# A change to a kernel

A Trainium2 kernel in Tile. Each change is traced through the code before it is run; then its result is given, and at the end why.

## The inputs

From the reference program:

~~~python
kernel_name = 'mk_hybrid_d1_jaxref_r8_484a71'
~~~

The reference program's inputs, by name, type and shape:

~~~text
L0_attn_a_x: float32 [4, 256, 512]
L0_attn_a_w_attn: float32 [1536, 512]
L0_attn_a_w_proj: float32 [512, 512]
L0_attn_a_adapter_wte: float32 [10, 512]
L0_attn_a_gating: float32 [1]
L0_attn_b_in_proj_w: float32 [18560, 512]
L0_attn_b_conv_w: float32 [10240, 1, 4]
L0_attn_b_conv_b: float32 [10240]
L0_attn_b_dt_bias: float32 [128]
L0_attn_b_A_log: float32 [128]
L0_attn_b_D: float32 [128]
L0_attn_b_norm_w: float32 [8192]
L0_attn_b_out_w: float32 [512, 8192]
L0_ffn_weight: float32 [512, 512]
L0_ffn_bias: float32 [512]
L0_ffn_centroids: float32 [64, 512]
L0_ffn_assignments: int32 [512]
~~~

## The kernel

This version passes the check below. Parts that the changes do not touch are left out, as marked.

~~~python
from contextlib import ExitStack
import numpy as np
import concourse.bass as bass
import concourse.tile as tile
from concourse import mybir
from concourse._compat import with_exitstack
F32 = mybir.dt.float32
F32R = mybir.dt.float32r
BF16 = mybir.dt.bfloat16
I32 = mybir.dt.int32
U32 = mybir.dt.uint32
AF = mybir.ActivationFunctionType
ALU = mybir.AluOpType
AX = mybir.AxisListType
PSUM = bass.MemoryType.PSUM
DRAM = bass.MemoryType.DRAM
P = 128
B, L, C = 4, 256, 512
NT = B * L
TT = NT // P
Q = 64
KC = C // P
NH, HD = 32, 16
NA = 10
H, PD, N, G = 128, 64, 128, 8
INTER = H * PD
NB = INTER // P
GB = NB // G
# ... lines 29 to 38 stand in the diff
NCOL = _at
NCOL_KEEP = COLS["ident"][1]
NCOL_ATTN = COLS["bdv"][1]
def constants():
    c = np.zeros((P, NCOL), np.float32)
    def put(name, v):
# ... lines 45 to 51 stand in the diff
        / np.float32(10000.0) ** (np.arange(0, HD, 2, dtype=np.float32) / np.float32(HD))
    ).astype(np.float32)
    angle = np.outer(np.arange(L, dtype=np.float32), theta).astype(np.float32)
    cos, sin = np.cos(angle), np.sin(angle)
    table = np.stack([np.concatenate([cos, cos], 1), np.concatenate([-sin, sin], 1)], 1)
    table = np.stack([table * np.float32(0.25), table], 1).astype(np.float32)
    put("rot", table.reshape(2, P, -1).transpose(1, 0, 2).reshape(P, -1))
    put("bdk", (r[:, None] // NA == np.arange(2)[None, :]).astype(np.float32))
    put("bdv", (np.arange(80)[:, None] // NA == r[None, :] // HD).astype(np.float32))
    put("idx", r[:, None].astype(np.float32))
    return c
@with_exitstack
def hybrid_kernel(
    ctx: ExitStack,
    tc: tile.TileContext,
    x_in, cst, wq, wk, wv, wte, wproj, gating,
    win, wdt, wout, nw, cw, cb, dskip, dtb, alog,
    ffw, ffb, asg, out,
):
    nc = tc.nc
    load = nc.sync.dma_start
# ... lines 73 to 76 left out
    ident = con.bitcast(F32)
# ... lines 78 to 83 left out
    def split(hl, v, engine=nc.vector):
        nc.scalar.copy(hl[0], v)
        engine.tensor_tensor(hl[1], v, hl[0].bitcast(F32), ALU.subtract)
    def mm3(o, ls, rs, first=True, last=True):
# ... lines 88 to 99 left out
    class Norm:
# ... lines 101 to 107 left out
        def root(self, a, b):
            r = self.rstd[:, a:b]
            ins = nc.scalar.activation(r, self.mv[:, a:b, 1], AF.Sqrt, bias=eps)
            nc.vector.reciprocal(r, r)
            return ins.ins
# ... lines 113 to 120 left out
        def scale(self, t, xn):
# ... lines 122 to 125 left out
        def turn(self, xn, tr, xs):
            for k in range(KC):
                nc.tensor.transpose(tr[:, k, :], xn[:, k * P : (k + 1) * P], ident)
            split(xs, tr)
        def turned(self, t, xn, tr, xs):
            self.scale(t, xn)
            self.turn(xn, tr, xs)
    class Feed:
        def __init__(self, name, w1, p2):
# ... lines 135 to 139 left out
            idx = t("i", [NCL, 1])
# ... lines 141 to 149 left out
        def weights(self, k, engine=nc.vector):
# ... lines 151 to 153 left out
        def tile(self, t, xs, halves):
            for j in range(2):
                self.products(xs, j, halves[j])
            self.chosen(t, halves)
# ... lines 158 to 160 left out
        def chosen(self, t, halves):
            p2 = self.p2
# ... lines 163 to 191 left out
    def attention(later):
        with ExitStack() as es:
            inner = ExitStack()
            pool = lambda name, bufs, **kw: es.enter_context(tc.tile_pool(name=name, bufs=bufs, **kw))
            w1 = pool("a_w", 1)
            p1 = pool("a1", 1)
            p2 = pool("a2", 2)
            p3 = pool("a3", 3)
            ps = pool("a_m", 3, space=PSUM)
# ... lines 201 to 204 left out
            rot = col("rot").rearrange("p (c f s d) -> p c f s d", c=2, f=2, s=2)
# ... lines 206 to 219 left out
            def normed(norm, t):
                xn = p1.tile([P, C], F32, name="axn", tag="axn")
                tr = ps.tile([P, KC, P], F32, name="tr", tag="m")
# ... lines 223 to 225 left out
            def projected(xs, w, where):
                pq = where[0].tile([P, C], F32, name="pq", tag=where[1])
                mm3(pq, [[v[:, k, :] for v in xs] for k in range(KC)],
                    [[v[:, k, :] for v in w] for k in range(KC)])
                return pq
# ... lines 231 to 264 left out
            AW = 8 * NA
# ... lines 266 to 361 left out
            def scores(b, u):
                qT, kT = turned_[b, u // 2]
                rs = state[b]["rs"]
                es_ = [p2.tile([P, 4, (c + 1) * P], F32, name=f"e{c}", tag=f"e{c}") for c in range(2)]
                made, tops = [], []
                for c in (1, 0):
                    n = (c + 1) * P
                    pair = [ps_s.tile([P, 2, n], F32, name="sc", tag="sc") for _ in range(2)]
                    for j in range(2):
                        blk = (u % 2) * 2 + j
                        for pr in range(2):
                            rows = slice(64 * pr, 64 * pr + 64)
                            nc.tensor.matmul(
                                pair[pr][:, j, :], qT[rows, blk, c * P : (c + 1) * P],
                                kT[rows, blk, :n], start=(j == 0), stop=False,
                            )
                    made += [(c, pr, sc) for pr, sc in enumerate(pair)]
                for c, pr, sc in made:
                    n = (c + 1) * P
                    nc.tensor.matmul(
                        sc[:, :, n - P :], identb, negb.unsqueeze(1).to_broadcast([P, 2, P]),
                        start=False, stop=True,
                    )
                    nm = p3.tile([P, 2], F32, name="nmx", tag="nmx", bufs=4)
                    nc.vector.tensor_reduce(nm, sc, AX.X, ALU.max, negate=True)
                    tops.append(nm)
                yield
                for (c, pr, sc), nm in zip(made, tops):
                    for j in range(2):
                        h = 4 * u + 2 * j + pr
                        nc.scalar.activation(
                            es_[c][:, 2 * j + pr, :], sc[:, j, :], AF.Exp,
                            bias=nm[:, j : j + 1], accum_out=rs[:, c, h : h + 1],
                        )
                all_es[8 * b + u] = es_
                yield
            def turn(es_):
                e0, e1 = (
                    p2.tile([P, 4, (2 - c) * P], F32, name=f"eT{c}", tag=f"eT{c}") for c in range(2)
                )
                for src, k, dst in (
                    (es_[0], 0, e0[:, :, :P]), (es_[1], 0, e0[:, :, P:]), (es_[1], 1, e1)
                ):
                    pt = ps.tile([P, 4, P], F32, name="ptr", tag="m")
                    for j in range(4):
                        nc.tensor.transpose(pt[:, j, :], src[:, j, k * P : (k + 1) * P], ident)
                    nc.scalar.copy(dst, pt) if src is es_[0] else nc.vector.tensor_copy(dst, pt)
                return e0, e1
            def weigh(b, u, eT):
                v = vs[b % 2]
                py = ps_y.tile([P, L], F32, name="py", tag="py")
                for j in range(4):
                    h = 4 * u + j
                    nc.tensor.matmul(
                        py[32 * j : 32 * j + 32, :], v[:, 0, h * HD : h * HD + 32], eT[0][:, j, :],
                        start=True, stop=False,
                    )
                for j in range(4):
                    h = 4 * u + j
                    nc.tensor.matmul(
                        py[32 * j : 32 * j + 32, P:], v[:, 1, h * HD : h * HD + 32], eT[1][:, j, :],
                        start=False, stop=True,
                    )
                ys = p2.tile([P, L], F32, name="ys")
                nc.vector.tensor_copy(ys, py)
                return ys
# ... lines 428 to 473 left out
            def closed(b, ks):
# ... lines 475 to 479 left out
                for k in ks:
                    y = st["y"][:, :, k * P : (k + 1) * P]
                    tr = ps.tile([P, L], F32, name="try2", tag="m")
# ... lines 483 to 490 left out
            def projected_out(b, c):
                po = ps.tile([P, C], F32, name="po", tag="m")
                cs = slice(c * P, (c + 1) * P)
# ... lines 494 to 496 left out
            def finished(b, c, po):
                t = 2 * b + c
                ins = nc.vector.tensor_tensor(x[:, t, :], x[:, t, :], po, ALU.add)
# ... lines 500 to 513 left out
            cs = p2.tile([P, NH, HD], F32, name="cs", tag="t1").rearrange("p h d -> p (h d)")
# ... lines 515 to 534 left out
            nc.gpsimd.tensor_copy(negb, col("neg"))
# ... lines 536 to 559 left out
            first = prepared(0)
# ... lines 561 to 573 left out
            with tc.manual_schedule(engines={nc.tensor.engine}):
                for i in range(n):
# ... lines 576 to 581 left out
                    scoring = scores(b, u)
# ... lines 583 to 619 left out
                    if i == 23:
                        inner.close()
                        feed = Feed("f", *(
                            later.enter_context(
                                tc.tile_pool(name=f"f{v}", bufs=v, side="right", reuse_waits="tile")
# ... lines 625 to 651 left out
                pos = [projected_out(b, c) for c in range(2)]
# ... lines 653 to 658 left out
                def turned_late(t):
                    tr = ps.tile([P, KC, P], F32, name="tr", tag="m")
# ... lines 661 to 665 left out
                halves = {t: [ps_s.tile([P, FH], F32, name="pd", tag="sc") for _ in range(2)] for t in xns}
# ... lines 667 to 673 left out
    def mixer(feed, later):
        with ExitStack() as es, ExitStack() as inner:
            pool = lambda name, bufs, **kw: es.enter_context(tc.tile_pool(name=name, bufs=bufs, **kw))
            inside = lambda name, bufs, **kw: inner.enter_context(tc.tile_pool(name=name, bufs=bufs, **kw))
            freed = {"reuse_waits": "tile"}
            w0 = pool("m0", 1, **freed)
            nw_s = w0.tile([P, NB], F32, name="nw_s")
            rg_s = [w0.tile([P, TT], F32, name=f"rg{i}") for i in range(2)]
            po_ = pool("mo", 2, **freed)
            ps = pool("m_m", 2, space=PSUM, **freed)
            w1 = inside("m1", 1, **freed)
            pw = inside("mw", 3, **freed)
            es_y, es_p = ExitStack(), ExitStack()
            ps_y = es_y.enter_context(tc.tile_pool(name="m_y", bufs=1, space=PSUM, side="right", **freed))
            ps_p = es_p.enter_context(tc.tile_pool(name="m_p", bufs=2, space=PSUM, **freed))
            NW = win.shape[0]
            raws, pieces = {}, {}
            xs = [w1.tile([P, KC, NT], F32R, name=f"mx{i}") for i in range(2)]
            def fetch(i):
                if i < NW and i not in raws:
                    raws[i] = pw.tile([P, KC, P], F32, name="wr", tag="wr", bufs=3)
                    load(raws[i], win[i])
            def prepare(i):
                for n in range(i, i + 3):
# ... lines 698 to 704 stand in the diff
            wdt_s = pw.tile([P, KC, P], F32, name="wdt_s", tag="wr", bufs=3)
# ... lines 706 to 713 stand in the diff
            prepare(1)
            cw_s = w1.tile([P, NB + 2 * G, 4], F32, name="cw_s")
            load(cw_s, cw)
# ... lines 717 to 723 stand in the diff
            feed.select(
                ps.tile([NCL, P], F32, name="cnt", tag="m"),
                ps_y.tile([P, B * L], F32, name="msk", tag="pyy")[:, :C],
            )
            first = [ps_p.tile([P, NT], F32, name="pp", tag="pp") for _ in range(2)]
            xns = {}
            def normalised(p):
                quarter = lambda j, n: project((wd, pieces[0])[j], first[j], slice(n * L, (n + 1) * L))
                if p > 0:
                    quarter(0, p - 1)
                if p < B:
                    for t in (2 * p, 2 * p + 1):
                        tr = ps.tile([P, KC, P], F32, name="tr", tag="m")
                        mnorm.turn(xns.pop(t), tr, [v[:, :, t * P : (t + 1) * P] for v in xs])
                if p > 0:
                    quarter(1, p - 1)
            for p in range(B):
                pin = {"pin": tc.keep_in_program_order} if p else {}
                ts = (2 * p, 2 * p + 1)
                if p == 0:
                    pin = {"pin": tc.keep_in_program_order}
# ... lines 745 to 747 left out
                    for t in ts:
# ... lines 749 to 752 left out
                        warmed(ps.tile([P, C], F32, name="warm", tag="m"), [x[:, t, :]])
                else:
                    for t in ts:
                        feed.take(t, **pin)
                    for t in ts:
                        mnorm.stats(t, **pin)
                    mnorm.root(2 * p, 2 * p + 2)
                    mnorm.shift(2 * p, 2 * p + 2)
                if p:
                    normalised(p - 1)
                for t in ts:
                    xns[t] = po_.tile([P, C], F32, name="mxn", tag="wo0", bufs=GB)
                    mnorm.scale_there(t, xns[t])
            normalised(B - 1)
            normalised(B)
            later.close()
            p2 = inside("m2", 2, **freed)
            cumd = dram.tile([H, NT], F32, name="cumd")
            col_t = w1.tile([P, H, TT], F32, name="col_t")
# ... lines 772 to 778 stand in the diff
            dtile = lambda n, j: [
                po_.tile([P, 512], F32, name=f"{n}{i}", tag=f"wo{j}", bufs=GB) for i in range(2)
            ]
            vs, es2, lgs, ss = dtile("dv", 0), dtile("de", 0), dtile("dl", 1), dtile("dsr", 1)
            for v, e, h in zip(vs, es2, hs):
                nc.scalar.activation(v, pp[:, h], AF.Identity, bias=dtb_s)
                nc.vector.scalar_tensor_tensor(e, v, -1.0, v, ALU.mult, ALU.min)
            for e in es2:
                nc.scalar.activation(e, e, AF.Exp)
            for e, lg in zip(es2, lgs):
                nc.scalar.activation(lg, e, AF.Ln, bias=ones[:, 0:1])
            for s, e in zip(ss, es2):
                nc.vector.tensor_scalar(s, e, 1.0 / 3.0, -0.5, ALU.mult, ALU.add)
                nc.vector.tensor_tensor(s, s, e, ALU.mult)
                nc.vector.scalar_tensor_tensor(s, s, 1.0, e, ALU.add, ALU.mult)
            pair = lambda v: v.rearrange("p (k u i) -> p k u i", u=2, i=Q)
            das, natural = dtile("dda", 1), dtile("dc", 0)
            dts, cums = (p2.tile([P, NT], F32, name=n, tag="x2", bufs=2) for n in ("ddt", "dcum"))
            suf = po_.tile([P, 512], F32, name="dsuf", tag="wo1", bufs=GB)
            for u, (s, e, lg, v, da, nat, h) in enumerate(zip(ss, es2, lgs, vs, das, natural, hs)):
# ... lines 799 to 801 left out
                apart = lambda t: t.rearrange("p (k i) -> p k i", i=Q)
# ... lines 803 to 813 left out
            for j in range(2):
                qs = slice(j * 4, j * 4 + 4)
                tr = ps.tile([P, 4, P], F32, name="trd", tag="m")
                for c in range(4):
                    nc.tensor.transpose(tr[:, c, :], cums[:, (4 * j + c) * P : (4 * j + c + 1) * P], ident)
                nc.scalar.copy(col_t[:, :, qs].rearrange("p h c -> p c h"), tr)
                tr = ps.tile([P, 2, P], F32, name="trs", tag="m")
                for c in range(2):
                    nc.tensor.transpose(tr[:, c, :], suf[:, (2 * j + c) * P : (2 * j + c + 1) * P], ident)
                nc.scalar.copy(end_t[:, :, j * 2 : j * 2 + 2].rearrange("p h c -> p c h"), tr)
                tr = ps.tile([P, 4, P], F32, name="trd", tag="m")
                for c in range(4):
                    nc.tensor.transpose(tr[:, c, :], dts[:, (4 * j + c) * P : (4 * j + c + 1) * P], ident)
                nc.scalar.activation(dt_t[:, qs, :], tr, AF.Relu)
            def piece(v, j, c, k=0, n=None):
                at, step = 4 * c + j * 7 + k * (1 + 2 * j), 1 + 2 * j
                n = 4 - c - k if n is None else n
                return v[:, at : at + (n - 1) * step + 1 : step, :]
            def pieces_of(v, at, step, n, pair):
# ... lines 833 to 843 stand in the diff
                )
                av = acc.rearrange("p (b t) -> p b t", b=B)
                pv = pp.rearrange("p (b t) -> p b t", b=B)
                for tap in range(3):
                    d = 3 - tap
                    nc.vector.scalar_tensor_tensor(
# ... lines 850 to 870 stand in the diff
                                o = (2 * u + j) * L + c * Q
                                nc.tensor.matmul(
# ... lines 873 to 934 stand in the diff
                    for c in range(4):
                        for u in range(2):
                            us = slice(u * Q, (u + 1) * Q)
                            for hh in range(2):
                                d = slice(hh * PD, (hh + 1) * PD)
                                nc.tensor.matmul(
                                    py[d, u, j * L + c * Q : (j + 1) * L].rearrange("p (k i) -> p k i", i=Q),
                                    xd[us, 4 * j + c, d], piece(es2[hh], j, c)[us],
# ... lines 943 to 999 stand in the diff
                mm3(po, [[v[:, k % 4, :] for v in hl] for k in ks], [wos[g][k] for k in ks],
                    half == 0, half == 1)
            def scaled(g, t, po):
                nc.vector.scalar_tensor_tensor(
                    x[:, t, :], po, rgs[g][:, t : t + 1], x[:, t, :], ALU.mult, ALU.add
                )
# ... lines 1006 to 1099 stand in the diff
            f1, f2 = pool("f1", 1, **freed), pool("f2", 2, **freed)
            feed = Feed("g", f1, f2)
            for k in range(KC):
                feed.weights(k)
            ov = out.rearrange("(t p) c -> p t c", p=P)
            turned_ = {}
            def fed(t):
                where = (ps_o, "po") if t == TT - 1 else (ps_d, "pd")
                feed.tile(
                    t, turned_.pop(t), [where[0].tile([P, FH], F32, name="pd", tag=where[1]) for _ in range(2)]
# ... lines 1110 to 1116 stand in the diff
                feed.norm.stats(t)
                rooted = feed.norm.root(t, t + 1)
                with tc.issue_after(rooted) if t == TT - 1 else ExitStack():
                    for n in range(*{TT - 2: (0, 0), TT - 1: (t - 2, t)}.get(t, (max(0, t - 1), t))):
                        fed(n)
                xn = f2.tile([P, C], F32, name="gxn", tag="gxn")
                tr = ps.tile([P, KC, P], F32, name="tr", tag="m")
                turned_[t] = [f2.tile([P, KC, P], F32R, name=f"gxs{j}", tag=f"gxs{j}", bufs=3) for j in range(2)]
                feed.norm.turned(t, xn, tr, turned_[t])
            primed(AF.Exp)
            fed(TT - 1)
            feed.select(ps.tile([NCL, P], F32, name="cnt", tag="m"), ps.tile([P, C], F32, name="msk", tag="m"))
            for t in range(TT):
                feed.take(t)
                load(ov[:, t, :], x[:, t, :])
    later = ExitStack()
    mixer(attention(later), later)
def arrange(inputs):
    f = {k[3:]: np.asarray(v) for k, v in inputs.items()}
    def turned(w):
        return np.ascontiguousarray(w.T.reshape(-1, P, w.shape[0]).transpose(1, 0, 2))
    wa = f["attn_a_w_attn"]
    wte = np.tile(f["attn_a_adapter_wte"], (8, 1))
    wi = f["attn_b_in_proj_w"]
    order = [2 * NB, 2 * NB + G]
# ... lines 1142 to 1151 stand in the diff
    cw = f["attn_b_conv_w"].reshape(-1, P, 4).transpose(1, 0, 2)
    a = {
        "x": f["attn_a_x"].reshape(NT, C),
        "cst": constants(),
        "wq": turned(wa[:C]),
        "wk": turned(wa[C : 2 * C]),
        "wv": turned(wa[2 * C :]),
        "wte": turned(wte),
        "wproj": turned(f["attn_a_w_proj"]),
        "gating": f["attn_a_gating"].reshape(1, 1),
        "win": win,
        "wdt": turned(wi[(2 * NB + 2 * G) * P :]),
        "wout": wo,
        "nw": f["attn_b_norm_w"].reshape(NB, P).T,
        "cw": cw,
        "cb": f["attn_b_conv_b"].reshape(-1, P).T,
        "dskip": np.repeat(f["attn_b_D"], PD).reshape(NB, P).T,
        "dtb": f["attn_b_dt_bias"].reshape(H, 1),
        "alog": f["attn_b_A_log"].reshape(H, 1),
        "ffw": turned(np.concatenate([f["ffn_centroids"], f["ffn_weight"]])).reshape(P, KC, 2, FH),
# ... lines 1172 to 1175 left out
def kernel(**inputs):
# ... lines 1177 to 1180 left out
    for name, a in arrange(inputs).items():
        arrays[f"in_{name}_dram"] = a
        args.append(
            nc.dram_tensor(
# ... lines 1185 to 1187 left out
    args.append(nc.dram_tensor("out_0_dram", (NT, C), F32, kind="ExternalOutput").ap())
# ... lines 1189 to 1192 left out
~~~

## The check

Each version is built for the chip and then run in the instruction-level simulator with its race detector on. The run must end, and the outputs must be finite and agree with the reference within bounds. A version can fail by a data race, a semaphore race, a deadlock, NaN or inf, wrong values, a read of memory that it has not written, or a refusal by the build. The simulator fills memory that was never written with NaN and refuses most reads of bytes that still belong to an earlier tile. Tile gives a tile its slot at its first write; tiles of one tag take their slots in the order in which the code first writes them, while other ready work may be reordered; a deadlock over slots is found when the kernel is built. The race detector takes semaphore waits and drains, with what follows from them, as order. Queue order serves between TensorE's matmuls and transposes, except in the row-tile case below; on another engine it does not order a compute instruction's write after an earlier compute instruction's read, whatever the distance. It also counts as data races, when nothing orders them, two engines on one PSUM bank and 32-partition quadrant, reads included; two matmuls from different row tiles of one tiling mode into one bank and quadrant; and two Pool instructions in which different Q7 cores both read or both write the same 16 partitions, the cores being counted from each operand's start partition. A wait on an engine's compute instruction covers its earlier compute instructions. Most reads of SBUF or PSUM bytes last written under another tensor's name are refused, padding included.

## Change 1, to the kernel above

~~~diff
--- before.py
+++ after.py
@@ -29,10 +29,11 @@
 NCL = 64
 FH = (NCL + C) // 2
 EPS = 1e-5
+NEXT = {3: "b", 4: "c"}
 COLS = {}
 _at = 0
 for _name, _w in (
-    ("ident", 128), ("neg", 128), ("rot", 128), ("bdk", 2), ("bdv", 128), ("idx", 1), ("past", 64),
+    ("ident", 128), ("neg", 128), ("rot", 128), ("bdk", 2), ("bdv", 128), ("idx", 1), ("tri", 256),
 ):
     COLS[_name] = (_at, _at + _w)
     _at += _w
@@ -45,7 +46,7 @@
         c[: v.shape[0], COLS[name][0] : COLS[name][1]] = v
     r = np.arange(P)
     put("ident", np.eye(P, dtype=np.float32))
-    put("past", np.where(np.arange(Q)[None, :] < r[:, None] % Q, -3e38, 0.0).astype(np.float32))
+    put("tri", (np.arange(L)[None, :] >= r[:, None] % Q).astype(np.float32))
     put("neg", np.where(r[None, :] > r[:, None], -1e30, 0.0).astype(np.float32))
     theta = (
         np.float32(1.0)
@@ -698,7 +699,17 @@
                     fetch(n)
                 if i < NW and i not in pieces:
                     pieces[i] = [pw.tile([P, KC, P], F32R, name=f"w{j}", tag=f"w{j}") for j in range(2)]
-                    split(pieces[i], raws.pop(i), nc.gpsimd if i < 5 else nc.vector)
+                    split(pieces[i], raws.pop(i), nc.gpsimd)
+            def upper_piece(i):
+                if i >= NW:
+                    return lambda: None
+                w = pieces[i] = [pw.tile([P, KC, P], F32R, name=f"w{j}", tag=f"w{j}") for j in range(2)]
+                r = raws.pop(i)
+                nc.scalar.copy(w[0], r)
+                def lower():
+                    nc.vector.tensor_tensor(w[1], r, w[0].bitcast(F32), ALU.subtract)
+                    fetch(i + 3)
+                return lower
             def project(w, pp, cols):
                 mm3(pp[:, cols], [[v[:, k, :] for v in w] for k in range(KC)],
                     [[v[:, k, cols] for v in xs] for k in range(KC)])
@@ -706,8 +717,8 @@
             load(wdt_s, wdt)
             wd = [pw.tile([P, KC, P], F32R, name=f"wd{i}", tag=f"w{i}") for i in range(2)]
             split(wd, wdt_s, nc.gpsimd)
-            past = w1.tile([P, Q], F32, name="past")
-            load(past, cst[:, COLS["past"][0] : COLS["past"][1]])
+            tri = w1.tile([P, L], F32, name="tri")
+            load(tri, cst[:, COLS["tri"][0] : COLS["tri"][1]])
             dtb_s = w1.tile([P, 1], F32, name="dtb_s")
             load(dtb_s, dtb)
             prepare(0)
@@ -717,7 +728,7 @@
             cb_s = w1.tile([P, NB + 2 * G], F32, name="cb_s")
             load(cb_s, cb)
             load(nw_s, nw)
-            nc.gpsimd.memset(w1.tile([P, 360], F32, name="fill1"), 0.0)
+            nc.gpsimd.memset(w1.tile([P, 168], F32, name="fill1"), 0.0)
             dh = w1.tile([P, NB], F32, name="dh")
             load(dh, dskip)
             mnorm = Norm("m")
@@ -772,7 +783,7 @@
             end_t = w1.tile([P, H, 4], F32, name="end_t")
             dt_t = w1.tile([P, TT, H], F32, name="dt_t")
             pp = first[0]
-            reset = p2.tile([P, NT], F32, name="reset", tag="sq")[:, :512]
+            reset = p2.tile([P, NT], F32, name="reset", tag="sq", bufs=1)[:, :512]
             nc.gpsimd.memset(reset, 1.0)
             nc.gpsimd.memset(reset.rearrange("p (c i) -> p c i", i=P)[:, :, 0:1], 0.0)
             hs = [slice(half * 512, half * 512 + 512) for half in range(2)]
@@ -833,11 +844,10 @@
                 r = v[:, at : at + (n - 1) * step + 1 : step, :]
                 part, *rest = [list(d) for d in r.ap]
                 return bass.AP(r.tensor, r.offset, [part, [pair * Q, 2], *rest])
-            silus = []
             def conv(pp, ch, inner):
                 acc = (
                     p2.tile([P, NT], F32, name="acc", tag="acc", bufs=1) if inner
-                    else po_.tile([P, NT], F32, name="bc", tag="gb", bufs=3)
+                    else po_.tile([P, NT], F32, name="bc", tag="gb", bufs=4)
                 )
                 nc.scalar.activation(
                     acc, pp, AF.Identity, bias=cb_s[:, ch : ch + 1], scale=cw_s[:, ch, 3:4]
@@ -850,21 +860,23 @@
                         av[:, :, d:], pv[:, :, : L - d], cw_s[:, ch, tap : tap + 1], av[:, :, d:],
                         ALU.mult, ALU.add,
                     )
-                if not inner:
-                    silus.append(nc.scalar.activation(acc, acc, AF.Silu).ins)
-                    return acc
+                return acc
+            def silu(acc):
+                nc.scalar.activation(acc, acc, AF.Silu)
+            def side_by_side(acc):
                 x2 = p2.tile([P, NT], F32, name="x2", tag="x2", bufs=2)
-                silus.append(nc.scalar.activation(
+                nc.scalar.activation(
                     pair(x2).rearrange("p k u i -> p u k i"),
                     acc.rearrange("p (u k i) -> p u k i", u=2, i=Q), AF.Silu,
-                ).ins)
+                )
                 return x2
             def scores(bt, ct):
                 gm = p2.tile([P, 20, Q], F32, name="gm", tag="gm")
+                yield gm
                 for j in range(2):
                     for cs in ((0, 1), (2, 3)):
                         pg = ps.tile([P, 512], F32, name="pg", tag="m")
-                        at = 0
+                        at, made = 0, []
                         for c in cs:
                             n = (4 - c) * Q
                             for u in range(2):
@@ -873,62 +885,65 @@
                                     pg[u * Q : (u + 1) * Q, at : at + n], bt[:, o : o + Q],
                                     ct[:, o : o + n], start=True, stop=True,
                                 )
+                            made.append((c, at, n))
                             at += n
-                        at = 0
-                        for c in cs:
-                            n = (4 - c) * Q
-                            nc.vector.tensor_copy(
-                                piece(gm, j, c), pg[:, at : at + n].rearrange("p (k i) -> p k i", i=Q)
+                        apart = lambda v: v.rearrange("p (k i) -> p k i", i=Q)
+                        for c, at, n in made:
+                            nc.vector.tensor_tensor(
+                                piece(gm, j, c), apart(pg[:, at : at + n]), apart(tri[:, :n]), ALU.mult
                             )
-                            at += n
-                return gm
+                        yield
             def rows(h):
-                r = p2.tile([P, 2 * L], F32, name="r", tag="r", bufs=4)
+                r = p2.tile([P, 2 * L], F32, name="r", tag="r", bufs=2)
                 for u in range(2):
                     load(
                         r[u * Q : (u + 1) * Q, :],
                         cumd[h : h + 1, u * 2 * L : (u + 1) * 2 * L].to_broadcast([Q, 2 * L]),
                     )
                 return r
-            def differences(h, r):
+            def own_and_next(e):
+                return pieces_of(e, 0, 4, 4, 7), pieces_of(e, 1, 8, 2, 9)
+            def differences(h):
                 e = p2.tile([P, 20, Q], F32, name="em", tag="em", bufs=3)
-                own, next_ = pieces_of(e, 0, 4, 4, 7), pieces_of(e, 1, 8, 2, 9)
-                rv = r.rearrange("p (j c i) -> p j c i", j=2, c=4)
+                own, next_ = own_and_next(e)
+                rv = rr[h].rearrange("p (j c i) -> p j c i", j=2, c=4)
                 cv = col_t[:, h, :].rearrange("p (j c) -> p j c", j=2).unsqueeze(3)
                 nc.vector.tensor_tensor(own, rv, cv.to_broadcast([P, 2, 4, Q]), ALU.subtract)
-                nc.gpsimd.tensor_tensor(
-                    own, own, past.unsqueeze(1).unsqueeze(1).to_broadcast([P, 2, 4, Q]), ALU.add
-                )
                 nc.vector.tensor_tensor(
                     next_, rv[:, :, 1::2, :], cv[:, :, 0::2].to_broadcast([P, 2, 2, Q]), ALU.subtract
                 )
+                return e
+            def exponentials(h, e):
+                r = rr.pop(h)
+                rv = r.rearrange("p (j c i) -> p j c i", j=2, c=4)
                 for j in range(2):
                     for c in range(2):
                         nc.scalar.activation(
                             piece(e, j, c, 2 - c, 2), rv[:, j, 2:, :], AF.Exp,
                             bias=end_t[:, h, 2 * j + c : 2 * j + c + 1],
                         )
+                own, next_ = own_and_next(e)
                 nc.scalar.activation(next_, next_, AF.Exp)
                 nc.scalar.activation(own, own, AF.Exp)
-                return e
+                if h + 2 < H:
+                    rr[h + 2] = rows(h + 2)
             def weighted(e, gm):
-                nc.vector.tensor_tensor(e, e, gm, ALU.mult)
+                flat = lambda v: v.rearrange("p k i -> p (k i)")
+                nc.vector.scalar_tensor_tensor(flat(e), flat(e), 3e38, flat(gm), ALU.min, ALU.mult)
             def turned(n, x2):
                 xd = p2.tile([P, TT, P], F32, name="xd", tag="xd", bufs=1)
-                for half in range(2):
-                    yield xd
+                trs = [ps.tile([P, 4, P], F32, name="trx", tag="m") for _ in range(2)]
+                for c in range(TT):
+                    nc.tensor.transpose(trs[c // 4][:, c % 4, :], x2[:, c * P : (c + 1) * P], ident)
+                for half, tr in enumerate(trs):
                     hs = slice(half * 4, half * 4 + 4)
-                    tr = ps.tile([P, 4, P], F32, name="trx", tag="m")
-                    for q in range(4):
-                        c = half * 4 + q
-                        nc.tensor.transpose(tr[:, q, :], x2[:, c * P : (c + 1) * P], ident)
                     nc.vector.tensor_tensor(
                         xd[:, hs, :].rearrange("p c (h d) -> p c h d", h=2),
                         tr.rearrange("p c (h d) -> p c h d", h=2),
                         dt_t[:, hs, 2 * n : 2 * n + 2].unsqueeze(3).to_broadcast([P, 4, 2, PD]),
                         ALU.mult,
                     )
-                yield
+                return xd
             def product(xd, es2):
                 py = ps_y.tile([P, 2, 2 * L], F32, name="pyy", tag="pyy")
                 for j in range(2):
@@ -943,57 +958,82 @@
                                     start=(c == 0), stop=(c == 3),
                                 )
                 return py
-            def gated(n, x2, gt, py, sq):
-                gb = po_.tile([P, NT], F32, name="gb", tag="gb", bufs=3)
+            def gated(n, x2, gt, py):
+                gb = po_.tile([P, NT], F32, name="gb", tag="gb", bufs=4)
                 for u, h in enumerate(hs):
                     k = lambda v: v.rearrange("p (k i) -> p k i", i=Q)
                     nc.vector.scalar_tensor_tensor(
                         k(gb[:, h]), pair(x2)[:, :, u], dh[:, n : n + 1], k(py[:, u]), ALU.mult, ALU.add
                     )
                 nc.vector.tensor_tensor(gb, gb, gt, ALU.mult)
+                return gb
+            def spilled(n, gb):
                 if n < NB - 1:
-                    load(spill[(n // GB) % 2][n % GB], gb)
+                    nc.scalar.dma_start(spill[(n // GB) % 2][n % GB], gb)
                 else:
                     last.append(gb)
-                if sq is None:
-                    sq = p2.tile([P, NT], F32, name="sq", tag="sq")
-                    nc.scalar.activation(sq, gb, AF.Square)
+            def squared(n, x2, gb):
+                g = n // GB
+                if g not in sqs:
+                    sqs[g] = p2.tile([P, NT], F32, name="sq", tag="sq", bufs=1)
+                    nc.scalar.activation(sqs[g], gb, AF.Square)
                 else:
                     nc.scalar.activation(x2, gb, AF.Square)
-                    (nc.gpsimd if n < NB - 1 else nc.vector).tensor_tensor(sq, sq, x2, ALU.add)
-                return sq
+                    (nc.gpsimd if n < NB - 1 else nc.vector).tensor_tensor(sqs[g], sqs[g], x2, ALU.add)
             last = []
             spill = [dram.tile([GB, P, NT], F32, name=f"spill{i}") for i in range(2)]
-            def out_weights(g, k):
-                r = po_.tile([P, C], F32, name="wor", tag="wor", bufs=2)
-                tc.keep_in_program_order(load(r, wout[g * GB + k]))
-                n = g * GB + k
+            wraws = {}
+            def fetch_out(n):
+                if n < NB:
+                    wraws[n] = po_.tile([P, C], F32, name="wor", tag="wor", bufs=4)
+                    load(wraws[n], wout[n])
+            def upper_out(n):
+                r = wraws.pop(n)
                 w = [po_.tile([P, C], F32R, name=f"wo{j}", tag=f"wo{j}", bufs=GB) for j in range(2)]
+                wos.setdefault(n // GB, []).append(w)
                 nc.scalar.activation(w[0], r, AF.Copy, scale=nw_s[:, n : n + 1])
-                nc.vector.scalar_tensor_tensor(
-                    w[1], r, nw_s[:, n : n + 1], w[0].bitcast(F32), ALU.mult, ALU.subtract
-                )
-                return w
-            def root(sq):
+                def lower():
+                    nc.vector.scalar_tensor_tensor(
+                        w[1], r, nw_s[:, n : n + 1], w[0].bitcast(F32), ALU.mult, ALU.subtract
+                    )
+                    if n % GB < 4:
+                        fetch_out(n + 4)
+                return lower
+            def sums(g):
+                sq = sqs.pop(g)
                 pq = ps.tile([P, TT], F32, name="pqs", tag="m")
                 for t in range(TT):
                     nc.tensor.matmul(
                         pq[:, t : t + 1], sq[:, t * P : (t + 1) * P], ones[:, 0:1], start=True, stop=True
                     )
+                return pq
+            def root(pq):
                 rg = rg_s.pop(0)
                 rg_s.append(rg)
                 nc.scalar.activation(rg, pq, AF.Sqrt, bias=eps, scale=1.0 / (GB * P))
-                nc.vector.reciprocal(rg, rg)
                 return rg
             def recall(g, t, half):
                 r = po_.tile([P, 4, P], F32, name="gr", tag="gr", bufs=2)
+                n = 3 if half == 1 and g == G - 1 else 4
+                load(
+                    r[:, :n, :],
+                    spill[g % 2][half * 4 : half * 4 + n, :, t * P : (t + 1) * P].rearrange("k p t -> p k t"),
+                )
+                return r
+            def upper_recalled(r, g, t, half):
                 s = [po_.tile([P, 4, P], F32R, name=f"gh{j}", tag=f"gh{j}", bufs=3) for j in range(2)]
-                ts = slice(t * P, (t + 1) * P)
                 n = 3 if half == 1 and g == G - 1 else 4
-                load(r[:, :n, :], spill[g % 2][half * 4 : half * 4 + n, :, ts].rearrange("k p t -> p k t"))
-                split([v[:, :n, :] for v in s], r[:, :n, :])
+                nc.scalar.copy(s[0][:, :n, :], r[:, :n, :])
                 if n < 4:
-                    split([v[:, n, :] for v in s], last[0][:, ts])
+                    split([v[:, n, :] for v in s], last[0][:, t * P : (t + 1) * P])
+                def lower():
+                    nc.vector.tensor_tensor(
+                        s[1][:, :n, :], r[:, :n, :], s[0][:, :n, :].bitcast(F32), ALU.subtract
+                    )
+                return s, lower
+            def parts(g, t, half):
+                s, lower = upper_recalled(recall(g, t, half), g, t, half)
+                lower()
                 return s
             def partial(po, g, hl, half):
                 ks = range(half * 4, half * 4 + 4)
@@ -1006,94 +1046,183 @@
             order = [("b", 0), ("c", 0)]
             for n in range(NB):
                 order += [("x", n), ("g", n)]
-                if n % GB == 6 and n // GB + 1 < G:
-                    order.append(("b", n // GB + 1))
-                if n % GB == 7 and n // GB + 1 < G:
-                    order.append(("c", n // GB + 1))
+                if n % GB in NEXT and n // GB + 1 < G:
+                    order.append((NEXT[n % GB], n // GB + 1))
             at = {v: i for i, v in enumerate(order)}
             def projected(kind, n):
-                i = at[kind, n]
-                prepare(i + 1)
-                prepare(i + 2)
-                w = pieces.pop(i)
-                if i == 0:
-                    return first[1]
+                w = pieces.pop(at[kind, n])
                 pp = (
                     ps_y.tile([P, NT], F32, name="pp", tag="pyy") if (kind, n) == ("g", 0)
                     else ps_p.tile([P, NT], F32, name="pp", tag="pp")
                 )
                 for half in range(2):
+                    yield pp
                     project(w, pp, slice(half * 512, half * 512 + 512))
+                yield pp
+            def whole(steps):
+                for pp in steps:
+                    pass
                 return pp
-            bt = conv(projected("b", 0), NB, False)
-            ct = conv(projected("c", 0), NB + G, False)
-            gms = {0: scores(bt, ct)}
-            rr = {h: rows(h) for h in range(4)}
-            stage, sqs, wos, rgs, todo = {}, {}, {}, {}, []
-            recalled = []
-            PER = {1: 2, 2: 1, 3: 1, 4: 1, 5: 1, 6: 1, 7: 1}
-            for i in range(NB + 1):
+            sqs, wos, rgs, gms, group, rr = {}, {}, {}, {}, {}, {}
+            prepare(1)
+            prepare(2)
+            group["b"] = conv(first[1], NB, False)
+            pieces.pop(0)
+            prepare(3)
+            fetch(6)
+            group["c"] = conv(whole(projected("c", 0)), NB + G, False)
+            for kind in "bc":
+                silu(group[kind])
+            scoring = scores(group["b"], group["c"])
+            gms[0] = next(scoring)
+            for _ in scoring:
+                pass
+            rr.update((h, rows(h)) for h in range(2))
+            halves, parted = {}, {}
+            def fetch_half(q, s):
+                halves[q, s] = recall(q, s // 2, s % 2)
+            def upper_half(q, s):
+                parted[q, s], lower = upper_recalled(halves.pop((q, s)), q, s // 2, s % 2)
+                def lower_and_fetch():
+                    lower()
+                    if 1 <= s <= 13:
+                        fetch_half(q, s + 2)
+                    elif s == 14 and q + 1 < G - 1:
+                        fetch_half(q + 1, 0)
+                return lower_and_fetch
+            def outer(q, t):
+                po = ps.tile([P, C], F32, name="pog", tag="m")
+                for half in range(2):
+                    partial(po, q, parted.pop((q, 2 * t + half)), half)
+                return q, t, po
+            xs2, gts, ems, xds, gbs = {}, {}, {}, {}, {}
+            late_ = []
+            def decays(i):
+                for h, e in zip((2 * i, 2 * i + 1), ems[i]):
+                    exponentials(h, e)
+            def turn(i):
+                xds[i] = turned(i, xs2[i])
+            def weigh(i):
+                for e in ems[i]:
+                    weighted(e, gms[i // GB])
+            def inner_products(i):
+                py = product(xds.pop(i), ems.pop(i))
+                gbs[i] = gated(i, xs2[i], gts.pop(i), py)
+            def block(i):
                 g, gi = divmod(i, GB)
-                if i < NB:
-                    x2 = conv(projected("x", i), i, True)
-                if 1 <= i <= NB:
-                    m = i - 1
-                    px2, gt, xd, em = stage.pop(m)
-                    py = product(xd, em)
-                    sq = sqs.get(m // GB)
-                    sqs[m // GB] = gated(m, px2, gt, py, sq)
-                if i < NB:
-                    pp = projected("g", i)
-                    gt = p2.tile([P, NT], F32, name="gt", tag="gt", bufs=1)
-                    nc.scalar.activation(gt, pp, AF.Silu)
-                    em = []
-                    for h in (2 * i, 2 * i + 1):
-                        with tc.issue_after(silus[2]) if i == 0 else ExitStack():
-                            em.append(differences(h, rr.pop(h)))
-                        if h + 4 < H:
-                            rr[h + 4] = rows(h + 4)
-                if gi == 0 and i >= GB:
-                    todo = [(g - 1, t) for t in range(TT)]
-                if gi == 1 and i >= GB:
-                    rgs[g - 1] = root(sqs.pop(g - 1))
-                if i < NB:
-                    turning = turned(i, x2)
-                    xd = next(turning)
-                    next(turning)
-                for _ in range(PER.get(gi, 0)):
-                    if recalled:
-                        q, t, hl = recalled.pop(0)
-                        po = ps.tile([P, C], F32, name="pog", tag="m")
-                        for half in range(2):
-                            partial(po, q, hl[half], half)
-                        scaled(q, t, po)
-                if i < NB:
-                    for _ in turning:
+                n = at["x", i]
+                lower = []
+                def lowered():
+                    for f in lower:
+                        f()
+                    lower.clear()
+                out = (g - 1, gi - 1) if gi else (g - 2, TT - 1)
+                if out[0] < 0:
+                    out = None
+                first_out = gi == 1
+                if i >= 2:
+                    spilled(i - 2, gbs[i - 2])
+                if g and gi == 1:
+                    fetch_half(g - 1, 1)
+                    fetch_half(g - 1, 2)
+                if late_:
+                    nc.vector.reciprocal(rgs[g - 1], rgs[g - 1])
+                    scaled(*late_.pop())
+                if g and gi == 2:
+                    upper_half(g - 1, 3)()
+                x_steps = projected("x", i)
+                next(x_steps)
+                next(x_steps)
+                if i:
+                    decays(i - 1)
+                waiting = [k for k in "bc" if k + "pp" in group]
+                for k in waiting:
+                    group[k] = conv(group.pop(k + "pp"), (NB if k == "b" else NB + G) + g + 1, False)
+                if i:
+                    turn(i - 1)
+                    weigh(i - 1)
+                acc = conv(next(x_steps), i, True)
+                if i >= 2:
+                    squared(i - 2, xs2.pop(i - 2), gbs.pop(i - 2))
+                done = outer(*out) if out and not first_out else None
+                lower.append(upper_piece(n + 2))
+                if g and gi >= 1:
+                    ss = {1: (1,), 2: (4, 5)}.get(gi, (2 * gi, 2 * gi + 1))
+                    lower.extend(upper_half(g - 1, s) for s in ss)
+                if g and gi == 1:
+                    lower.extend(upper_out((g - 1) * GB + k) for k in range(4, 8))
+                xs2[i] = side_by_side(acc)
+                for k in waiting:
+                    silu(group[k])
+                if done:
+                    scaled(*done)
+                lowered()
+                g_steps = projected("g", i)
+                next(g_steps)
+                if not done:
+                    next(g_steps)
+                if i:
+                    inner_products(i - 1)
+                if done:
+                    next(g_steps)
+                scoring = None
+                if gi == 6 and g + 1 < G:
+                    scoring = scores(group.pop("b"), group.pop("c"))
+                    gms[g + 1] = next(scoring)
+                    next(scoring)
+                    next(scoring)
+                pp = next(g_steps)
+                lower.append(upper_piece(n + 3))
+                if g and gi == 0:
+                    lower.append(upper_half(g - 1, 0))
+                    lower.extend(upper_out((g - 1) * GB + k) for k in range(4))
+                if g and gi == 1:
+                    lower.append(upper_half(g - 1, 2))
+                ems[i] = [differences(h) for h in (2 * i, 2 * i + 1)]
+                lowered()
+                if scoring:
+                    for _ in scoring:
                         pass
-                    if gi == 6 and g + 1 < G:
-                        bt = conv(projected("b", g + 1), NB + g + 1, False)
-                    if gi == 7 and g + 1 < G:
-                        ct = conv(projected("c", g + 1), NB + G + g + 1, False)
-                        gms[g + 1] = scores(bt, ct)
-                    for e in em:
-                        weighted(e, gms[g])
-                    stage[i] = (x2, gt, xd, em)
-                for _ in range(PER.get(gi + 1, 0) if i < NB else 0):
-                    if todo:
-                        q, t = todo.pop(0)
-                        recalled.append((q, t, [recall(q, t, half) for half in range(2)]))
-                if gi >= 6 and g < G:
-                    ks = {6: (0, 1, 2, 3), 7: (4, 5, 6, 7)}[gi]
-                    wos.setdefault(g, []).extend(out_weights(g, k) for k in ks)
+                if gi == 6:
+                    for k in range(4):
+                        fetch_out(g * GB + k)
+                if g == 0 and gi == 7:
+                    fetch_half(0, 0)
+                gts[i] = p2.tile([P, NT], F32, name="gt", tag="gt", bufs=1)
+                nc.scalar.activation(gts[i], pp, AF.Silu)
+                if g and first_out:
+                    rgs[g - 1] = root(sums(g - 1))
+                    late_.append(outer(*out))
+                if gi in NEXT and g + 1 < G:
+                    group[NEXT[gi] + "pp"] = whole(projected(NEXT[gi], g + 1))
+                    upper_piece(n + 4)()
+            with tc.manual_schedule(
+                engines={e.engine for e in (nc.tensor, nc.scalar, nc.vector, nc.gpsimd)}
+            ):
+                for i in range(NB):
+                    block(i)
+            i = NB - 1
+            spilled(i - 1, gbs[i - 1])
+            decays(i)
+            turn(i)
+            weigh(i)
+            squared(i - 1, xs2.pop(i - 1), gbs.pop(i - 1))
+            scaled(*outer(G - 2, TT - 1))
+            inner_products(i)
+            spilled(i, gbs[i])
+            squared(i, xs2.pop(i), gbs.pop(i))
+            for k in range(GB):
+                upper_out((G - 1) * GB + k)()
             es_p.close()
             ps_o = pool("m_o", 4, space=PSUM, **freed)
             pos = {}
             def begun(t):
                 pos[t] = ps_o.tile([P, C], F32, name="pog", tag="po")
-                partial(pos[t], G - 1, recall(G - 1, t, 0), 0)
+                partial(pos[t], G - 1, parts(G - 1, t, 0), 0)
             for t in range(4):
                 begun(t)
-            rgs[G - 1] = root(sqs.pop(G - 1))
+            rgs[G - 1] = root(sums(G - 1))
+            nc.vector.reciprocal(rgs[G - 1], rgs[G - 1])
             es_y.close()
             inner.close()
             ps_d = pool("f_d", 2, space=PSUM, side="right", **freed)
@@ -1110,7 +1239,7 @@
                 )
             for t in range(TT):
                 po = pos.pop(t)
-                partial(po, G - 1, recall(G - 1, t, 1), 1)
+                partial(po, G - 1, parts(G - 1, t, 1), 1)
                 scaled(G - 1, t, po)
                 if t + 4 < TT:
                     begun(t + 4)
@@ -1142,10 +1271,8 @@
     for n in range(NB):
         order += [NB + n, n]
         g, gi = divmod(n, GB)
-        if g + 1 < G and gi == 6:
-            order.append(2 * NB + g + 1)
-        if g + 1 < G and gi == 7:
-            order.append(2 * NB + G + g + 1)
+        if g + 1 < G and gi in NEXT:
+            order.append(2 * NB + (0 if NEXT[gi] == "b" else G) + g + 1)
     blocks = wi[: (2 * NB + 2 * G) * P].reshape(-1, P, KC, P)[order]
     win = np.ascontiguousarray(blocks.transpose(0, 3, 2, 1))
     wo = f["attn_b_out_w"].T.reshape(NB, P, C)
~~~

### Trace

1. Hunks in order.
- Constants: `NEXT = {3: "b", 4: "c"}`; `past` (64 columns) becomes `tri` (256 columns, 1 where column >= p % 64).
- `prepare` always splits on GpSimd; new `upper_piece` allocates tags `w0`/`w1`, reads a `wr` raw, fetches `i + 3`.
- `tri` tile [P, 256]; `fill1` 360 -> 168; `reset` and `sq` get bufs=1.
- `conv` loses its Silu; tag `gb` 3 -> 4.
- `scores` becomes a generator and multiplies by `tri`.
- `r` 4 -> 2; `exponentials` is split off; `weighted` clamps at 3e38.
- `turned` holds two `m` tiles; `spilled` issues from ScalarE; `wor` 2 -> 4.
- `sums`/`root`, `recall`/`upper_recalled` are split (tags `gr` 2, `gh` 3).
- The main loop becomes `block(i)` under `manual_schedule` on four engines; tail and `arrange` follow.

2. SBUF change per partition: `tri` +768 B, `fill1` -768 B, `gb` +4096, `wor` +4096, `r` -4096, `sq` -4096 (bufs 2 -> 1). The net is zero. The `con` size is in omitted lines; `tri` is the last column group.

3. Masking without `past`. In `own`, entries with i < p % 64 now give `exp(r - col)` of a positive argument. Can this overflow fp32? It needs a cumulative dt·|A| above 88 within 64 steps; the drawn inputs are not printed. The Trainium skill (ScalarE activation tables) says an exponent above the high threshold selects a saturation cubic; it does not say whether that gives inf. In `weighted`, `min(e, 3e38) * gm` with `gm` zero from `tri` gives 0, so no NaN reaches the product. An inf could still stand in `em` between `nc.scalar.activation(own, own, AF.Exp)` and the clamp. The clamp constant exists for that case. `tri[:, :n]` masks only the first 64 columns, the diagonal piece, since later columns exceed p % 64. The mask values agree with the old ones.

4. Piece indices. Order: b0=0, c0=1, x0=2, g0=3, ..., x3=8, g3=9, b1=10, x4=11, g4=12, c1=13, x5=14. Before the loop, pieces 0 to 3 are prepared; `prepare(3)` fetches up to 5, then `fetch(6)`. Raw 6 needs the slot of raw 3, already split. Block 0 (n=2) uppers 4 and 5 and fetches 7, 8. Block 3 (n=8) uppers 10, 11, 12; block 4 (n=11) uppers 13, 14, 15; block 5 (n=14) needs 14, 15. Each piece is made once. `arrange` uses the same order.

5. Tags `w0`/`w1`, 3 slots. In block i, `upper_piece(n + 2)` comes after the x matmuls: live are n+1, n+2. `upper_piece(n + 3)` follows the g matmuls; `upper_piece(n + 4)` follows the b/c projection. Never more than three are held.

6. Tag `gb`, 4 slots. Allocation order: b0, c0, gb0 (block 1), gb1, gb2, b1 (block 4, early), gb3, c1 (block 5, early), gb4, gb5 (block 6). `gbs[i-2]` dies at `squared(i - 2)` in block i. At c1: gb3, b1 live. At gb4: b1, c1 live, gb3 squared earlier in the block. At gb5: b1, c1 live (`scores` follows), gb4 squared. The peak is three plus a pending spill, within four.

7. `ps_p` tag `pp`, 2 slots. Block 3 ends with bpp; block 4's x takes the g3 slot, freed by the Silu at the end of block 3. `conv` reads bpp early in block 4, before g4 allocates. g0 uses `pyy`, and its Silu ends block 0 before `product` in block 1. No cycle.

8. `x2` (2), `em` (3), `r` (2), `gt` (1). `xs2[i]` is written after `squared(i - 2)` frees x2[i-2]. `ems[i]` (two tiles) is written after `inner_products(i - 1)` on TensorE, which precedes it in program order. `rows(h + 2)` is loaded after `exponentials(h)`, its `differences` comes late in the same block. `gts[i]` follows `gated(i - 1)`. `sqs[g]` is first written in block (g,2); `sums(g - 1)` ran at the end of block (g,1). All close.

9. Does `sums(g - 1)` see all eight squares? `squared(i - 2)` in block (g,1) handles n = 8g-1, the last of group g-1, earlier in that block. Complete.

10. Spill and recall. Block (0,7) spills n=5, then `fetch_half(0, 0)` reads k=0..3, written by block 5. Block (1,1) spills n=7 before `fetch_half(0, 1)` reads k=4..7. Buffer `spill[0]` is rewritten with n=16 in block (2,2); the last fetch for q=0 is s=15, from the lower of s=13 in block (1,6). For q=6, s=14 fetches nothing since `q + 1 < G - 1` fails; the tail recalls group 7 with `parts`, after n=62 is spilled and 63 goes to `last`.

11. `gr`, 2 slots. Half 0 is consumed at the end of block (g,0). Block (g,1) fetches 1, 2; lower(1) fetches 3 into the slot of 1; lower(2) fetches 4. Block (g,2): upper 3 fetches 5; lowers 4, 5 fetch 6, 7. Block (g,7): uppers 14, 15; lower(14) fetches the next half 0. These loads wait on the sync queue for VectorE work that precedes them.

12. `gh`, 3 slots. Block (g,1): 0, 1, 2 live, `outer` t=0 at the end frees 0, 1. Block (g,2): upper 3, `outer` t=1 consumes 2, 3, then uppers 4, 5. Block (g,7): t=6 consumes 12, 13, uppers 14, 15; block (g+1,0) runs `outer(g-1, 7)` before upper half 0. Fits.

13. `wo0`/`wo1`, 8 slots, and `wor`, 4. In block (g,0) `outer(g-2, 7)` reads all eight old weights before `upper_out` k=0..3. Those raws were fetched at gi=6; lowers fetch k=4..7 for block (g,1). In the tail `outer(6, 7)` precedes the eight `upper_out` calls, and the lowers of k=0..3 each fetch ahead by four.

14. Tag `m`, 2 slots. The late `po` of block (g,1) is read by `scaled(*late_.pop())` at the top of block (g,2), before `turned` needs both slots. The reciprocal runs once per group. `rg_s` alternates; `rgs[g-2]` is last read in block (g,0). In block gi=6 `done` is scaled before the `pg` tiles. `outer` follows the VectorE reads of `trs`.

15. Interleaved accumulation: the two halves of `pp` lie in separate banks, and each half's `mm3` is unbroken. `scalar_tensor_tensor` reads two SBUF tensors from partition 0. `tri` is SBUF, `pg` the single PSUM input. In `scores` and `product` the row and column tiles are as the unchanged lines write them.

16. Weighing. No slot cycle, stale read or index slip was found. The remaining risk is the unmasked Exp of step 3, an inf on the way, closed for outputs by `ALU.min` with 3e38 and the zero in `gm`. The forecast is a pass.

Verdict before the run: it passes the check (chance of passing: 62 in 100).

### Result

The version produced NaN or inf.

~~~text
NonfiniteError: dt.float32@em_5224_set:[[1280, 128], [448, 2], [256, 4], [1, 64]]_acted has 32256 nonfinite elements, 49.21875%
~~~

## Why change 1 failed

Another version passed the same check. Against the failing version:

~~~diff
--- before.py
+++ after.py
@@ -924,12 +924,12 @@
                         )
                 own, next_ = own_and_next(e)
                 nc.scalar.activation(next_, next_, AF.Exp)
-                nc.scalar.activation(own, own, AF.Exp)
+                nc.scalar.activation(own, own, AF.Relu, scale=-1.0)
+                nc.scalar.activation(own, own, AF.Exp, scale=-1.0)
                 if h + 2 < H:
                     rr[h + 2] = rows(h + 2)
             def weighted(e, gm):
-                flat = lambda v: v.rearrange("p k i -> p (k i)")
-                nc.vector.scalar_tensor_tensor(flat(e), flat(e), 3e38, flat(gm), ALU.min, ALU.mult)
+                nc.vector.tensor_tensor(e, e, gm, ALU.mult)
             def turned(n, x2):
                 xd = p2.tile([P, TT, P], F32, name="xd", tag="xd", bufs=1)
                 trs = [ps.tile([P, 4, P], F32, name="trx", tag="m") for _ in range(2)]
~~~

Change 1 removes the GpSimd add of `past` (-3e38 where i < p % 64). In the passing kernel that add ran before `nc.scalar.activation(own, own, AF.Exp)` and sent those entries to 0. Now the Exp sees `rv - cv` unmasked, positive there.

The pattern in the message is `own`: `pieces_of(e, 0, 4, 4, 7)` gives steps 7·64 = 448 and 4·64 = 256, over 128·2·4·64 = 65536 elements. The masked triangle holds 64·63/2 = 2016 entries per 64 partitions, 4032 per piece, 32256 over 8 pieces. That equals the reported count, so likely every masked entry overflowed.

The deciding rule comes from the message: a nonfinite activation result stops the run. The clamp `ALU.min` with 3e38 in `weighted` runs later.

The repair applies `AF.Relu, scale=-1.0` and then `AF.Exp, scale=-1.0`, which is exp(min(x, 0)), at most 1. Kept entries with x ≤ 0 are unchanged, and the zeros from `tri` in `gm` clear the rest. This cures the overflow at its source.

On a chip (not run) the clamp and the zero in `gm` would together give 0 for +inf or a finite result, so likely only the checker objects.

The trace in hindsight. Step 3 reached the place: "An inf could still stand in `em` between `nc.scalar.activation(own, own, AF.Exp)` and the clamp. The clamp constant exists for that case." It left the overflow as a possibility because the inputs are not printed.

Step 16 then went wrong: the risk was called "an inf on the way, closed for outputs by `ALU.min` with 3e38 and the zero in `gm`". It assumed that only outputs must be finite, while the check's list of failures says "NaN or inf" without limiting it to the outputs.

The printed code gave the sign: a clamp at 3e38 placed after the Exp serves only if the Exp overflows, and the removed `past` add was the one line that bounded the argument. The trace named no second fault.

To carry over. When a change moves a mask from before an Exp to after it, check whether the formerly masked arguments are still bounded at the Exp itself; a clamp further on does not keep the intermediate tile finite, and this check stops on that tile.
